# A change to a kernel

A Trainium2 kernel in raw Bass. Each change is traced through the code before it is run; then its result is given, and at the end why.

## The kernel

This version passes the check below. Parts that the changes do not touch are left out, as marked.

~~~python
from contextlib import ExitStack
import concourse.bass as bass
from concourse import mybir
F32 = mybir.dt.float32
F32R = mybir.dt.float32r
BF16 = mybir.dt.bfloat16
I32 = mybir.dt.int32
U32 = mybir.dt.uint32
ALU = mybir.AluOpType
ACT = mybir.ActivationFunctionType
AX = mybir.AxisListType.X
P = 128
D = 128
SEQ = 256
# ... lines 15 to 34 left out
        self.eng, self.sem, self.base, self.n = eng, sem, base, 0
# ... lines 36 to 39 left out
class Stage:
# ... lines 41 to 43 left out
    def sb(self, name, shape, dt=F32):
        return self.ctx.enter_context(self.nc.sbuf_tensor(name, shape, dt))
    def bank(self, name, banks=1):
        return self.ctx.enter_context(self.nc.psum_tensor(name, [P, 512 * banks], F32))
    def sem(self, name):
        s = self.nc.alloc_semaphore(name)
        self.sems.append(s)
        return s
# ... lines 52 to 59 left out
def sparse_constants(nc, ctx, G):
    C = {}
    C["before"] = ctx.enter_context(nc.sbuf_tensor("before", [P, P], BF16))
    C["ones"] = ctx.enter_context(nc.sbuf_tensor("ones", [P, P], BF16))
    C["ids"] = ctx.enter_context(nc.sbuf_tensor("ids", [P, 2, NTT], F32))
    C["rank"] = ctx.enter_context(nc.sbuf_tensor("rank", [P, E], F32))
    C["eidx"] = ctx.enter_context(nc.sbuf_tensor("eidx", [P, E], F32))
    C["ebase"] = ctx.enter_context(nc.sbuf_tensor("ebase", [P, E], F32))
    C["thr"] = ctx.enter_context(nc.sbuf_tensor("thr", [P, CAP // TILE], F32))
    C["kidx"] = ctx.enter_context(nc.sbuf_tensor("kidx", [P, NTAB], F32))
    C["krow"] = ctx.enter_context(nc.sbuf_tensor("krow", [P, NTAB], F32))
    C["slot"] = ctx.enter_context(nc.sbuf_tensor("slot", [P, TILE // P], F32))
    C["e_one"] = ctx.enter_context(nc.sbuf_tensor("e_one", [P, E], F32))
# ... lines 73 to 88 left out
    G["XBUF"] = nc.dram_tensor("xbuf", (E * CAP, ROWW), F32, kind="Internal").ap()
    G["YBUF"] = nc.dram_tensor("ybuf", (2 * NTOK, D), F32, kind="Internal").ap()
class Router:
    def __init__(self, nc, st, tag, G, kind, tiles):
        self.G, self.gelu, self.T, self.K = G, kind == "gelu", tiles, G[kind]
        sb, sem = (lambda n, s, d=F32: st.sb(f"{tag}_{n}", s, d)), (lambda n: st.sem(f"{tag}_{n}"))
# ... lines 95 to 113 left out
    def first_max(self, dve, n):
        self.at(dve, n, 1)
        dve.reduce_max(self.r1[:, :], self.lg[:, :, :], AX).then_inc(self.route_step, 1)
# ... lines 117 to 123 left out
    def first_lowest(self, dve, n):
        self.at(dve, n, 4)
        dve.reduce_max(self.r2[:, :], self.o1[:, :, :], AX).then_inc(self.route_step, 1)
# ... lines 127 to 129 left out
    def others(self, dve, n):
        self.at(dve, n, 6)
        dve.scalar_tensor_tensor(self.o2[:, :, :], self.oh[:, :, 0, :], -3e38, self.lg[:, :, :], ALU.mult, ALU.add).then_inc(self.route_step, 1)
    def second_max(self, dve, n):
        self.at(dve, n, 7)
        dve.reduce_max(self.r3[:, :], self.o2[:, :, :], AX).then_inc(self.route_step, 1)
# ... lines 136 to 142 left out
    def second_lowest(self, dve, n):
        self.at(dve, n, 10)
        dve.reduce_max(self.r2[:, :], self.o1[:, :, :], AX).then_inc(self.route_step, 1)
# ... lines 146 to 151 left out
    def counted(self, dve, n):
        dve.wait_ge(self.m_ready, n + 1)
        dve.reduce_sum(self.Msum[:, :], self.Mb[:, :, :].rearrange("p t e -> p e t"), AX).then_inc(self.route_step, 1)
    def prefix(self, pe, n, out):
# ... lines 156 to 158 left out
        for t in range(self.T - 1):
            pe.matmul(pos[:, t + 1:self.T, :], C["ones"][:, :], self.Mb[:, t:t + 1, :].to_broadcast([P, self.T - 1 - t, E]), start=False, stop=False, skip_group_check=True)
# ... lines 161 to 168 left out
    def places(self, dve, n):
        self.at(dve, n, 15)
        dve.reduce_sum(self.dstf[:, :, :], self.prod[:, :, :, :], AX).then_inc(self.route_step, 1)
# ... lines 172 to 178 left out
def sparse_expert_stage(nc, tag, kind, G, w):
    X, ident, C, XBUF, YBUF = G["X"], G["ident"], G["C"], G["XBUF"], G["YBUF"]
# ... lines 181 to 193 left out
    sb, sem = (lambda n, s, d=F32: st.sb(f"{tag}_{n}", s, d)), (lambda n: st.sem(f"{tag}_{n}"))
# ... lines 195 to 205 left out
    e2, S, den = [sb(n, [P, NTT]) for n in ("e2", "S", "den")]
# ... lines 207 to 254 left out
    with st.block() as block:
# ... lines 256 to 377 left out
        def _(dve):
# ... lines 379 to 444 left out
            ch(dve.reduce_sum(cE[:, :], cmp_[:, :, :], AX))
# ... lines 446 to 457 left out
            ch(dve.reduce_sum(expk[:, :], pk[:, :, :], AX))
            ch(dve.reduce_sum(rowk[:, :], ge[:, :, :], AX))
# ... lines 460 to 467 left out
            ch(dve.reduce_sum(remk[:, :], pk[:, :, :], AX))
# ... lines 469 to 522 left out
            ch(dve.reduce_sum(S[:, :], l2[:, :, :], AX))
# ... lines 524 to 566 left out
        def _(pe):
            def turn(b):
# ... lines 569 to 574 left out
                for t in range(TPB):
                    last = pe.transpose(bank[:, t * P:(t + 1) * P], xs[0][:, b * TPB + t, 0:D], ident[:, :])
# ... lines 577 to 629 left out
            def tile_turn(k):
# ... lines 631 to 634 left out
                for h in range(HT):
                    last = pe.transpose(xtb[:, h * P:(h + 1) * P], xr[r][:, h, 0:D], ident[:, :])
# ... lines 637 to 672 left out
def make_globals(nc, ctx):
    G = {}
    G["X"] = ctx.enter_context(nc.sbuf_tensor("X", [P, NT, D], F32))
    G["ident"] = ctx.enter_context(nc.sbuf_tensor("ident", [P, P], F32))
# ... lines 677 to 694 left out
def init_globals(nc, G, x):
# ... lines 696 to 699 left out
    X, ident, C = G["X"], G["ident"], G["C"]
    xs = G["xs"]
    with st.block() as block:
# ... lines 703 to 727 left out
        def _(pool):
            small = dict(allow_small_or_imprecise_dtypes=True)
            pool.memset(ident[:, :], 0.0)
# ... lines 731 to 734 left out
            pool.affine_select(out=ident[:, :], in_=ident[:, :], compare_op=ALU.not_equal, fill=1.0, base=0,
# ... lines 736 to 748 left out
            pool.iota(C["slot"][:, :], [[P, TILE // P]], base=0, channel_multiplier=1, **small)
    st.close()
def gelu_args(a):
    return {k: a[f"L0_ffn_{k}"] for k in ("gate_w", "gate_b", "sh_w1", "sh_b1", "sh_w2", "sh_b2", "ew1", "eb1", "ew2", "eb2")} | {"eps": 1e-5}
def swiglu_args(a):
    return {"gate_w": a["L1_ffn_router_w"], "norm_w": a["L1_ffn_norm2_w"], "eps": 1e-6} | {k: a["L1_ffn_" + k] for k in ("sh_gate", "sh_up", "sh_down", "e_gate", "e_up", "e_down")}
def attention_stage(nc, tag, kind, G, w):
    X, Y, ident = G["X"], G.get("Y"), G["ident"]
    diff, full, masked = kind == "diff", kind == "full", kind != "full"
    NMAP, QUAD, NQ = 16, 4, 4
    DH, DV = (16, 32) if diff else (8, 8)
    GR = 32
    NTL = NMAP * GR // P
    NV = NMAP // 2 if diff else NMAP
    VW = NV * DV
    NC = VW // P
    OV = DV + 1
    VG = 64 if diff else 32
    NS = 2 if diff else 1
    PW = 384 if masked else 512
    SCALE = float(DH) ** -0.5
    XS = X[:, :, :].rearrange("p (s t) d -> p s t d", t=TPS)
    YS = Y[:, :, :].rearrange("p (s t) d -> p s t d", t=TPS) if full else None
    S0 = PAD // TPS
    st = Stage(nc)
    sb, sem = (lambda n, s, d=F32: st.sb(f"{tag}_{n}", s, d)), (lambda n: st.sem(f"{tag}_{n}"))
    spare, spare2 = sb("spare", [P, 1]), sb("spare2", [P, 1])
    epst = sb("epst", [P, 4])
    stats, mv = sb("stats", [P, TPS, 6]), sb("mv", [P, TPS, 2])
    rs, rs2, rs3 = sb("rs", [P, TPS]), sb("rs2", [P, TPS]), sb("rs3", [P, TPS])
    half, epsr = sb("half", [P, 32]), sb("epsr", [P, TPS])
    nil, inv_dv, eps_dv = sb("nil", [P, TPS]), sb("inv_dv", [P, 16]), sb("eps_dv", [P, 16])
    xn = sb("xn", [P, TPS, D])
    xT = sb("xT", [P, SEQ])
    split = not diff
    QT = F32R if split else F32
    Q1 = [sb(f"Q1_{k}", [P, NTL * SEQ], QT) for k in range(2)]
    K1 = [sb(f"K1_{k}", [P, NTL * SEQ], QT) for k in range(2)]
    Q2 = [sb(f"Q2_{k}", [P, SEQ], QT) for k in range(2)]
    MROW = 3 * DH if split else DH
    if diff:
        Qr, Kr = [[sb(f"{n}r_{k}", [P, NTL * SEQ], F32R) for k in range(2)] for n in "QK"]
    QS, KS = (Qr, Kr) if diff else (Q1, K1)
    if split:
        high, low = sb("high", [P, 512], F32R), sb("low", [P, 512], F32R)
    V = [sb(f"V_{k}", [P, TPS, NV, VG]) for k in range(2)]
    Pm = [sb(f"Pm{k}", [P, QUAD, PW]) for k in range(2)]
    OT = sb("OT", [P, NS * SEQ])
    padm = [sb(f"padm{k}", [P, TPS, QUAD, GR]) for k in range(2)]
    O = sb("O", [P, TPS, NMAP, OV])
    rec = sb("rec", [P, TPS, NMAP])
    ctx = sb("ctx", [P, TPS, VW])
    cT = sb("cT", [P, NC * SEQ])
    credit = sb("credit", [P, 16])
    mean_next, rs_next = [G[n][:, :].rearrange("p (s t) -> p s t", t=TPS) for n in ("mean", "rs")]
    stats_next, mv_next, var_next, eps_next = sb("stats_next", [P, TPS, 6]), sb("mv_next", [P, TPS, 2]), sb("var_next", [P, TPS]), sb("eps_next", [P, TPS])
    sq_next = sb("sq_next", [P, TPS])
    if full:
        squares_next, ssq_next, inv_d = sb("squares_next", [P, TPS, D]), sb("ssq_next", [P, TPS]), sb("inv_d", [P, TPS])
    if diff:
        T2 = sb("T2", [P, TPS, NMAP, DV])
        Dd = sb("Dd", [P, TPS, NV, DV])
        ss, sm, sm2, rr = [sb(n, [P, TPS * NV]) for n in ("ss", "sm", "sm2", "rr")]
        lamr = sb("lamr", [P, 4, NV * DH])
        lamp = sb("lamp", [P, 2, NV * DH])
        lams, lame, econst = sb("lams", [P, 2 * NV]), sb("lame", [P, 2 * NV]), sb("econst", [P, 2 * NV])
        wmap = sb("wmap", [P, NV, 2])
    raw = sb("raw", [P, 2 * NMAP * DH])
    wqk = None if split else [sb(f"w{n}", [P, NTL * P]) for n in "qk"]
    wv, wo = sb("wv", [P, VW]), sb("wo", [P, NC * D])
    rows, colc = sb("rows", [P, QUAD]), sb("colc", [P, 1])
# ... lines 820 to 826 stand in the diff
    w_in, qkv_in, c_pool, w_step, started = sem("w_in"), sem("qkv_in"), sem("c_pool"), sem("w_step"), sem("started")
    mv_ready, rstd_ready, xhat_ready, xn_ready = [sem(n) for n in ("mv_ready", "rstd_ready", "xhat_ready", "xn_ready")]
    misc_full, misc_read = sem("misc_full"), sem("misc_read")
    s_psum, s_free, pool_chain = sem("s_psum"), sem("s_free"), sem("pool_chain")
    t_psum, t_free, p_used, o_free = sem("t_psum"), sem("t_free"), sem("p_used"), sem("o_free")
    ot_read, ob_full, mt_full, mt_read = sem("ot_read"), sem("ob_full"), sem("mt_full"), sem("mt_read")
    v_step = sem("v_step")
    o_set, p_set, p_filled, p_masked = sem("o_set"), sem("p_set"), sem("p_filled"), sem("p_masked")
    norm_chain, ss_ready, rr_ready, ctx_ready = sem("norm_chain"), sem("ss_ready"), sem("rr_ready"), sem("ctx_ready")
    ss_mean, stat_step = sem("ss_mean"), sem("stat_step")
    next_step, mv_next_ready, next_chain, rs_next_ready = sem("next_step"), sem("mv_next_ready"), sem("next_chain"), sem("rs_next_ready")
    RA = 1 if diff else 0
    if split:
        before = ["T", "D", "QK0", "QK1", "QK2", "QK3", "V", "T1", "D1"]
        order = ["QK0", "QK1", "QK2", "V", "QK3", "T", "ctxT", "y", "D"]
        routed_order = ["RT0", "QK0", "QK1", "QK2", "V", "QK3", "T", "RT1", "ctxT", "y", "D"]
    else:
        before = ["T", "QK0", "QK1", "QK2", "QK3", "V", "T1", "QK0n"]
        order = ["QK1", "QK2", "V", "QK3", "T", "ctxT", "QK0", "y"]
        routed_order = ["QK1", "RT0", "QK2", "V", "QK3", "T", "ctxT", "RT1", "QK0", "y"]
    NM, NMR, N0 = len(order), len(routed_order), len(before)
    lead = {n: k for k, n in enumerate(before)}
    NP = NSEQ // 2
    def offset(i, p):
        if isinstance(i, int):
            extra = min(max(i - 1, 0), EARLY) * (NMR - NM)
            return N0 + i * 2 * NM + p * NM + extra
        return N0 + i * (NM + NMR) - (NMR - NM) + p * NM
    def use(i, p, name):
        starts = p == 1 and (not isinstance(i, int) or 1 <= i <= EARLY)
        return offset(i, p) + (routed_order if starts else order).index(name)
    def bank_of(i, p, name):
        starts = p == 1 and (not isinstance(i, int) or 1 <= i <= EARLY)
        return shared[(N0 + p * NM + (routed_order if starts else order).index(name)) % 2]
    def keys(t):
        if masked:
            return slice(P, 3 * P) if t == 0 else slice(0, P)
        return slice(t * SEQ, (t + 1) * SEQ)
    lead_bank = {n: shared[k % 2] for k, n in enumerate(before)}
# ... lines 866 to 872 stand in the diff
                 (1, 0, 0): ("taken", "places", "place")}
        PLACE, NORM = (1, 0), {(1, 0, 1): 0, (1, 3, 0): 1}
    else:
        RSLOT = {(0, 0, 0): ("first_max",), (0, 0, 1): ("first_gaps", "first_ranks"), (0, 2, 0): ("first_lowest", "first_choice"),
                 (0, 3, 0): ("others", "second_max"), (1, 0, 0): ("second_gaps",), (1, 0, 1): ("second_ranks", "second_lowest", "second_choice", "chosen"),
                 (1, 1, 0): ("counted", "taken"), (1, 2, 0): ("places", "place")}
        PLACE, NORM = (1, 1), {} if full else {(0, 3, 0): 0, (1, 2, 0): 1}
    FIRST_SEND = 4 * NQ + 5 if diff else 6 * NQ
    SENDS = (1, 1, 2, 0) if full else (1, 0, 2, 1)
    sent, R = w["sent"], w["next"]
    RSRC = X if R == "gelu" else Y
    RXS = [a[:, :, :].rearrange("p (s t) c -> p s t c", t=TPS) for a in G["xs"]]
    RL2 = G["l2"][:, :, :].rearrange("p (b t) e -> p b t e", t=TPB)
    RD2 = G["d2"][:, :].rearrange("p (b t) -> p b t", t=TPB)
    RDST = G["dst"][:, :, :].rearrange("p (b t) c -> p b t c", t=TPB)
    RSRCS = RSRC[:, :, :].rearrange("p (s t) d -> p s t d", t=TPS)
    route = Router(nc, st, tag, G, R, TPB)
    rxT = sb("rxT", [P, BLK])
    rlp = mbank[:, SEQ:SEQ + TPB * E]
    if "clear" in w:
        zero, zero_set = sb("zero", [P, 16 * ROWW]), sem("zero_set")
        CLEARS = E * CAP // P // 16
    rxn_ready, rcopy_ready = sem("rxn_ready"), sem("rcopy_ready")
    NROOT = 5 if full else 1
    NNORM = 5 if diff else 1
    NWIN = 16 * (1 + (4 + P // DV if diff else 0) + (1 if full else 0))
    with st.block() as block:
        @block.sync
        def _(sp):
            n = NMAP * DH
            sp.dma_start(raw[:, 0:n], w["wq"]).then_inc(qkv_in, 16)
            sp.dma_start(raw[:, n:2 * n], w["wk"]).then_inc(qkv_in, 16)
            sp.dma_start(wv[:, :], w["wv"]).then_inc(qkv_in, 16)
            if diff:
                for k, name in enumerate(("lambda_q1", "lambda_q2", "lambda_k1", "lambda_k2")):
                    sp.dma_start(lamr[:, k, :], w[name].rearrange("h d -> (h d)").unsqueeze(0).to_broadcast([P, NV * DH])).then_inc(w_in, 16)
                for k in range(P // DV):
                    sp.dma_start(outsc[k * DV:(k + 1) * DV, :], w["rms_scale"].rearrange("(p a) -> p a", a=1)).then_inc(w_in, 16)
            if full:
                sp.dma_start(insc[:, :], w["norm_w"].rearrange("(p a) -> p a", a=1)).then_inc(w_in, 16)
            sp.dma_start(wo[:, :].rearrange("p (c d) -> p c d", d=D), w["wo"].rearrange("(c p) d -> p c d", p=P)).then_inc(w_in, 16)
            if "clear" in w:
                load_rest(sp, G, w["x"])
                load_constants(sp, G, w["gelu"], w["swiglu"])
                sp.wait_ge(w_in, NWIN)
                sp.wait_ge(G["x_rest"], 16)
                sp.wait_ge(G["consts_in"], G["consts"])
                sp.wait_ge(zero_set, 1)
                flat = G["XBUF"].rearrange("(p r) c -> p (r c)", p=P)
                for k in range(CLEARS):
                    sp.dma_start(flat[:, k * 16 * ROWW:(k + 1) * 16 * ROWW], zero[:, :]).then_inc(G["rows_zero"], 16)
                sp.wait_ge(G["rows_zero"], 16 * CLEARS)
        @block.gpsimd
        def _(pool):
            def root(b):
                pool.wait_ge(mv_ready, b + 1)
                if full and b > 0:
                    pool.wait_ge(xn_ready, b)
                ch = Chain(pool, pool_chain, b * NROOT)
                ch(pool.tensor_tensor(rs2[:, :], mv[:, :, 1], epst[:, 0:mv.shape[1]], ALU.add))
                last = pool.tensor_tensor(rs[:, :], rs2[:, :], half[:, 0:TPS], ALU.pow)
                if full:
                    ch(last)
                    ch(pool.tensor_tensor(rs2[:, :], rs[:, :], rs[:, :], ALU.mult))
                    ch(pool.tensor_tensor(rs3[:, :], rs2[:, :], mv[:, :, 1], ALU.mult))
                    ch(pool.tensor_tensor(rs2[:, :], rs3[:, :], epsr[:, :], ALU.add))
                    last = pool.tensor_tensor(rs3[:, :], rs2[:, :], half[:, 0:TPS], ALU.pow)
                last.then_inc(rstd_ready, 1)
            NNEXT = 2 if full else 1
            def next_root(b):
                s = b + S0 - 2
# ... lines 944 to 971 left out
            if masked:
                pool.memset(mf[:, :, :], 0.0)
# ... lines 974 to 978 left out
            if masked:
                pool.affine_select(out=mf[:, 0:2, :], in_=mf[:, 0:2, :],
# ... lines 981 to 1023 left out
            for b in range(NSEQ):
                for g in range(NQ):
                    n = b * NQ + g
                    if masked:
# ... lines 1028 to 1050 left out
                    if masked:
# ... lines 1052 to 1073 left out
        def _(act):
# ... lines 1075 to 1081 left out
            def dense(m, n, misc):
                act.wait_ge(misc_full, m + 1)
                act.activation(high[:, :], misc[:, :], ACT.Identity).then_inc(dense_high, 1)
# ... lines 1085 to 1097 left out
            def exp(n, h, r):
# ... lines 1099 to 1102 left out
                act.activation(Pm[r][:, j:j + 2, :], tbank[:, :].rearrange("p (j k) -> p j k", j=2)[:, :, 0:PW], ACT.Exp, scale=SCALE).then_inc(t_free, 1)
# ... lines 1104 to 1115 left out
            act.activation(Pm[1][:, :, :].rearrange("p j (c k) -> p (j c) k", k=P), ident[:, :].unsqueeze(1).to_broadcast([P, QUAD * PW // P, P]),
# ... lines 1117 to 1182 left out
                            x_turned(use(i, p, "T"), bank_of(i, p, "T"))
                        else:
                            if starts and p == 1 and not split:
                                route_turned(i - 1, 1, use(i, p, "RT1"), bank_of(i, p, "RT1"))
                            if split:
                                dense(use(i, p, "D"), b + 2, bank_of(i, p, "D"))
                            else:
                                quads(use(i, p, "QK0"), 0, p, bank_of(i, p, "QK0"))
                        if ends and p == 0 and g == 0:
                            route_copied(i - 2, 1)
            pair(0, False, False)
            act.wait_ge(G["consts_in"], G["consts"])
            pair(1, True, False)
            for i in range(2, NP - 1):
                pair(i, True, True)
            pair(NP - 1, False, True)
            products(NSEQ * NQ)
            context(NSEQ * NQ, 3, None)
            ctx_turned(NEND, tail_bank[0])
            if full:
                squares_of_next(NSEQ, NEND)
                squares_of_next(NSEQ + 1, NEND + 2)
        @block.vector
        def _(dve):
            for j, s in enumerate([s_free, t_free, p_used, o_free, mt_read, rs_next_ready] + [p_masked] * masked):
                dve.memset(credit[:, j:j + 1], 0.0).then_inc(s, 1)
            def stat(b):
                if full and b > 2:
                    dve.wait_ge(xhat_ready, b)
                for t in range(TPS):
                    last = dve.bn_stats(stats[:, t, :], XS[:, b + S0, t, :])
                last.then_inc(stat_step, 1)
                dve.wait_ge(stat_step, b + 1)
                dve.memset(spare[:, :], 0.0)
                for t in range(TPS):
                    last = dve.bn_aggr(mv[:, t, :], stats[:, t, :])
                last.then_inc(mv_ready, 1)
            def norm(b):
                dve.wait_ge(rstd_ready, b + 1)
                for t in range(TPS):
                    last = dve.tensor_scalar(YS[:, b + S0, t, :] if full else xn[:, t, :], XS[:, b + S0, t, :], mv[:, t, 0:1], rs[:, t:t + 1], ALU.subtract, ALU.mult)
                last.then_inc(xhat_ready if full else xn_ready, 1)
            def norm2(b):
                dve.wait_ge(xhat_ready, b + 1)
                for t in range(TPS):
                    last = dve.tensor_scalar(xn[:, t, :], YS[:, b + S0, t, :], rs3[:, t:t + 1], None, ALU.mult)
                last.then_inc(xn_ready, 1)
            dve.memset(G["Mrun"][:, :], 0.0)
            if "clear" in w:
                dve.wait_ge(G["x_first"], 16)
            stat(0)
            def dense_low(m, n, misc):
                dve.wait_ge(dense_high, n + 1)
                dve.wait_ge(misc_read, m)
                dve.tensor_tensor(low[:, :], misc[:, :], high[:, :].bitcast(F32), ALU.subtract).then_inc(misc_read, 1)
            if not split:
                for n in range(2):
                    last = dve.memset(wqk[n][:, :], 0.0)
                last.then_inc(w_step, 1)
            norm(0)
            if full:
                norm2(0)
            dve.wait_ge(c_pool, 2)
            dve.reduce_sum(colc[:, :], rows[:, :], AX)
            if not split:
                dve.wait_ge(w_step, 1)
            dve.wait_ge(qkv_in, 48)
            for n in range(0 if split else 2):
                dve.tensor_copy(wqk[n][:, :].rearrange("p (h g) -> p h g", g=GR)[:, :, 0:DH],
                                raw[:, n * NMAP * DH:(n + 1) * NMAP * DH].rearrange("p (h d) -> p h d", d=DH))
            dve.memset(credit[:, 13:14], 0.0).then_inc(started, 1)
# ... lines 1254 to 1261 stand in the diff
            dve.memset(O[:, :, :, :], 1.0)
            dve.wait_ge(v_step, 1)
            for k in range(2):
                last = dve.memset(V[k][:, :, :, DV:OV], 1.0)
            last.then_inc(o_set, 1)
            def top(n, h, r, lead_in=False):
                dve.wait_ge(s_psum, n * 2 + h + 1)
                if h == 0 and not lead_in:
# ... lines 1270 to 1278 stand in the diff
                last.then_inc(s_free, 1)
            def with_max(n, g, q, read=None):
                dve.wait_ge(mt_full, n + 1)
                if read:
                    read()
                dve.tensor_tensor(Q2[g % 2][:, :], Q1[q][:, g * SEQ:(g + 1) * SEQ].bitcast(F32), mbank[:, 0:SEQ], ALU.add).then_inc(mt_read, 1)
            def reciprocals(k):
                dve.wait_ge(o_free, k * NQ + 2)
                dve.reciprocal(rec[:, :, :], O[:, :, :, DV]).then_inc(norm_chain, 1)
            def weights(k):
                dve.wait_ge(norm_chain, k * NNORM + 1)
                dve.tensor_tensor(rec[:, :, :], rec[:, :, :], wmap[:, :, :].rearrange("p h s -> p (h s)").unsqueeze(1).to_broadcast([P, TPS, NMAP]), ALU.mult).then_inc(norm_chain, 1)
                dve.wait_ge(norm_chain, k * NNORM + 2)
                dve.tensor_tensor(T2[:, :, :, :], O[:, :, :, 0:DV], rec[:, :, :].unsqueeze(3).to_broadcast([P, TPS, NMAP, DV]), ALU.mult).then_inc(norm_chain, 1)
            def difference(k):
                tv = T2[:, :, :, :].rearrange("p t (h s) d -> p (t h) s d", s=2)
                dve.wait_ge(norm_chain, k * NNORM + 3)
                dve.tensor_tensor(dv_, tv[:, :, 0, :], tv[:, :, 1, :], ALU.add).then_inc(norm_chain, 1)
            def squares(k):
                dve.wait_ge(norm_chain, k * NNORM + 4)
                dve.tensor_tensor(T2[:, 0, :, :], dv_, dv_, ALU.mult).then_inc(norm_chain, 1)
            def square_sums(k):
                dve.wait_ge(norm_chain, k * NNORM + 5)
                dve.reduce_sum(ss[:, :], T2[:, 0, :, :], AX).then_inc(ss_ready, 1)
            def context(k):
                if diff:
                    dve.wait_ge(rr_ready, k + 1)
                    dve.tensor_tensor(ctx[:, :, :].rearrange("p t (h d) -> p (t h) d", d=DV), dv_,
                                      rr[:, :].unsqueeze(2).to_broadcast([P, TPS * NV, DV]), ALU.mult).then_inc(ctx_ready, 1)
                else:
                    dve.wait_ge(norm_chain, k + 1)
                    dve.tensor_tensor(ctx[:, :, :].rearrange("p t (h d) -> p t h d", d=DV), O[:, :, :, 0:DV],
                                      rec[:, :, :].unsqueeze(3).to_broadcast([P, TPS, NMAP, DV]), ALU.mult).then_inc(ctx_ready, 1)
            def add_y(k, m, misc):
                dve.wait_ge(misc_full, m + 1)
                dve.wait_ge(misc_read, m)
                y = misc[:, 0:SEQ].rearrange("p (t d) -> p t d", d=D)
                dst = YS if full else XS
                dve.tensor_tensor(dst[:, k + S0 - 1, :, :], y, dst[:, k + S0 - 1, :, :], ALU.add).then_inc(misc_read, 1)
            def next_stat(b, settled):
                s = b + S0 - 2
                dve.wait_ge(misc_read, settled)
                dve.memset(spare2[:, :], 0.0)
                for t in range(TPS):
                    last = dve.bn_stats(stats_next[:, t, :], (YS if full else XS)[:, s, t, :])
                last.then_inc(next_step, 1)
                dve.wait_ge(rs_next_ready, b + 1)
                dve.wait_ge(next_step, b + 1)
                dve.memset(spare[:, :], 0.0)
                for t in range(TPS):
                    last = dve.bn_aggr(mv_next[:, t, :], stats_next[:, t, :])
                last.then_inc(mv_next_ready, 1)
            if diff:
                dv_ = Dd[:, :, :, :].rearrange("p t h d -> p (t h) d")
                steps = {(1, 0): (reciprocals, weights), (1, 1): (difference, squares), (2, 0): (square_sums, norm), (2, 1): (context,)}
                steps |= {(0, 0): (next_stat,), (0, 1): (stat,)}
            else:
                steps = {(0, 1): (next_stat,), (1, 0): (reciprocals,), (1, 1): (context, norm), (2, 1): (stat,)}
                if full:
                    steps = {(1, 0): (reciprocals,), (2, 1): (stat,)}
# ... lines 1339 to 1344 stand in the diff
                    if (n, h) == (0, 0):
                        norm(1)
                        if full:
                            norm2(1)
            if split:
                dense_low(lead["D1"], 1, lead_bank["D1"])
                stat(2)
            if diff:
                dve.wait_ge(w_in, NWIN)
                dve.tensor_scalar(outsc[:, :], outsc[:, :], 1.0 - 0.8, None, ALU.mult)
                dve.tensor_tensor(lamp[:, :, :], lamr[:, 0:2, :], lamr[:, 2:4, :], ALU.mult).then_inc(w_step, 1)
                dve.memset(wmap[:, :, 0:1], 1.0)
                dve.wait_ge(w_step, 2)
                dve.reduce_sum(lams[:, :], lamp[:, :, :].rearrange("p a (h d) -> p (a h) d", d=DH), AX).then_inc(w_step, 1)
            with_max(0, 0, 0)
            if diff:
                dve.wait_ge(c_pool, 3)
                dve.tensor_tensor(lamp[:, 0, 0:NV], lame[:, NV:2 * NV], lame[:, 0:NV], ALU.subtract).then_inc(w_step, 1)
                dve.wait_ge(w_step, 4)
                dve.tensor_scalar(wmap[:, :, 1], lamp[:, 0, 0:NV], 0.8, None, ALU.subtract)
            if "clear" in w:
                dve.wait_ge(G["x_rest"], 16)
            def route_norm(q):
                dve.wait_ge(rs_next_ready, q + 4)
                for t in range(TPS):
                    last = dve.tensor_scalar(RXS[0][:, q, t, 0:D], RSRCS[:, q + S0, t, :], mean_next[:, q + S0, t:t + 1], rs_next[:, q + S0, t:t + 1], ALU.subtract, ALU.mult)
                last.then_inc(rxn_ready, 1)
            def route_part(key, n):
                for part in RSLOT.get(key, ()):
                    if part == "first_max":
                        route.first_max(dve, n)
                    elif part == "first_gaps":
                        route.first_gaps(dve, n, RL2[:, n, :, :])
                    elif part == "first_ranks":
                        route.first_ranks(dve, n)
                    elif part == "first_lowest":
                        route.first_lowest(dve, n)
                    elif part == "first_choice":
                        route.first_choice(dve, n)
                    elif part == "others":
                        route.others(dve, n)
                    elif part == "second_max":
                        route.second_max(dve, n)
                    elif part == "second_gaps":
                        route.second_gaps(dve, n, RD2[:, n, :])
                    elif part == "second_ranks":
                        route.second_ranks(dve, n)
                    elif part == "second_lowest":
                        route.second_lowest(dve, n)
                    elif part == "second_choice":
                        route.second_choice(dve, n)
                    elif part == "chosen":
                        route.chosen(dve, n)
                    elif part == "counted":
                        route.counted(dve, n)
                    elif part == "taken":
                        route.taken(dve, n, True)
                    elif part == "places":
                        route.places(dve, n)
                    else:
                        route.place(dve, n, RDST[:, n, :, :])
            def pair(i, starts, ends):
                for p in range(2):
                    b = i * 2 + p
                    for g in range(NQ):
                        n = b * NQ + g
                        top(n + 2, 0, g % 2)
                        read = None
                        if ends and (p, g) == (0, 0):
                            read = lambda: route.read_logits(dve, i - 2, rlp)
                        elif ends and (p, g) == PLACE:
                            read = lambda: route.read_places(dve, i - 2, rlp)
                        with_max(n + 1, (g + 1) % NQ, p if g < NQ - 1 else 1 - p, read)
                        for half_ in range(2):
                            if half_:
                                top(n + 2, 1, g % 2)
                            for step in steps.get((g, half_), ()):
                                if step is next_stat:
                                    step(b, offset(i, p))
                                elif step is not stat or not isinstance(b, int) or b + ahead[stat] < NSEQ + 2:
                                    step(b + ahead.get(step, 0))
                            if starts and (p, g, half_) in NORM:
                                route_norm(2 * (i - 1) + NORM[p, g, half_])
                            if ends:
                                route_part((p, g, half_), i - 2)
                    add_y(b, use(i, p, "y"), bank_of(i, p, "y"))
                    if split:
                        dense_low(use(i, p, "D"), b + 2, bank_of(i, p, "D"))
            pair(0, False, False)
            dve.wait_ge(G["consts_in"], G["consts"])
            pair(1, True, False)
            for i in range(2, NP - 1):
                pair(i, True, True)
            pair(NP - 1, False, True)
            for key in sorted(steps):
                for step in steps[key]:
                    if step is next_stat:
                        step(NSEQ, NEND)
                    elif step not in ahead:
                        step(NSEQ)
            add_y(NSEQ, NEND + 1, tail_bank[1])
            if not full:
                next_stat(NSEQ + 1, NEND + 2)
        @block.tensor
        def _(pe):
            def free_bank(m):
                if not isinstance(m, int) or m > 1:
                    pe.wait_ge(misc_read, m - 1)
            def turn(b, m, misc):
                free_bank(m)
                pe.wait_ge(xn_ready, b + 1)
                for t in range(TPS):
                    last = pe.transpose(misc[:, t * P:(t + 1) * P], xn[:, t, :], ident[:, :])
                last.then_inc(misc_full, 1)
            def project_dense(m, misc, turned):
                free_bank(m)
                pe.wait_ge(misc_read, turned + 1)
                for n in range(2):
                    last = pe.matmul(misc[:, n * SEQ:(n + 1) * SEQ], raw[:, n * P:(n + 1) * P], xT[:, :], start=True, stop=True)
                last.then_inc(misc_full, 1)
            def project(m, k, misc, turned=None):
                free_bank(m)
                if split:
                    if turned is not None:
                        pe.wait_ge(misc_read, turned + 1)
                    part = slice(k % 2 * SEQ, (k % 2 + 1) * SEQ)
                    for r in range(2):
                        c = (k // 2 * 2 + r) * P
                        lo = c + (0 if k % 2 else 8)
                        pe.matmul(misc[:, r * SEQ:(r + 1) * SEQ], G["spread"]["k" if k % 2 else "q"][:, c:c + P], high[:, part], start=True, stop=False)
                        last = pe.matmul(misc[:, r * SEQ:(r + 1) * SEQ], G["spread"]["one"][:, lo:lo + P], low[:, part], start=False, stop=True)
                    last.then_inc(misc_full, 1)
                    return
                if turned is not None:
                    pe.wait_ge(misc_read, turned + 1)
                for r in range(2):
                    c = (k // 2 * 2 + r) * P
                    last = pe.matmul(misc[:, r * SEQ:(r + 1) * SEQ], wqk[k % 2][:, c:c + P], xT[:, :], start=True, stop=True)
                last.then_inc(misc_full, 1)
            def values(m, misc):
                free_bank(m)
# ... lines 1486 to 1499 stand in the diff
                for k in range(2):
                    r = slice((2 - 2 * h + k) * GR, (3 - 2 * h + k) * GR)
                    last = pe.matmul(tbank[:, k * 512 + keys(t).start:k * 512 + keys(t).stop], K1[q][r, c + t * P:c + (t + 1) * P], Q2[g % 2][r, q0:SEQ],
                                     start=True, stop=True)
                return last
            def scores(n, h, g, q, first=False):
                pe.wait_ge(s_free, n * 2 + h + 1)
                if not first:
# ... lines 1508 to 1516 stand in the diff
                    score_t(h, g, q, 0)
                score(h, gs, qs, 1).then_inc(s_psum, 1)
                if not first:
                    score_t(h, g, q, 1).then_inc(t_psum, 1)
            def weigh(n, g, q):
                pe.wait_ge(p_masked if masked else t_free, n * 2 + 1)
                pe.wait_ge(o_free, n + 1)
                for s in range(TPS):
                    q0 = P if masked and s == 1 else 0
                    for h in range(QUAD // NS):
                        last = pe.matmul(obank[h * VG:(h + 1) * VG, 0:NS * SEQ].rearrange("p (s q) -> p s q", s=NS)[:, :, q0:],
                                         V[q][:, s, g * QUAD // NS + h, :], Pm[g % 2][:, h * NS:(h + 1) * NS, keys(s)],
                                         start=s == 0, stop=True, skip_group_check=s > 0, tile_position=(0, h * VG))
                last.then_inc(p_used, 1)
            def turn_back(n):
                pe.wait_ge(ot_read, n + 1)
                for c in range(NS * TPS):
                    last = pe.transpose(obank[:, c * P:(c + 1) * P], OT[:, c * P:(c + 1) * P], ident[:, :])
                last.then_inc(ob_full, 1)
            def turn_max(n, r):
                pe.wait_ge(mt_read, n + 1)
                pe.wait_ge(s_free, n * 2 + 3)
                for t in range(TPS):
                    last = pe.transpose(mbank[:, t * P:(t + 1) * P], padm[r][:, t, :, :].rearrange("p r g -> p (r g)"), ident[:, :])
                last.then_inc(mt_full, 1)
            def turn_ctx(k, m, misc):
                free_bank(m)
                pe.wait_ge(ctx_ready, k + 1)
                for c in range(NC):
                    for t in range(TPS):
                        last = pe.transpose(misc[:, (c * TPS + t) * P:(c * TPS + t + 1) * P], ctx[:, t, c * P:(c + 1) * P], ident[:, :])
                last.then_inc(misc_full, 1)
            def project_out(m, misc, turned):
                free_bank(m)
                pe.wait_ge(misc_read, turned + 1)
                for t in range(TPS):
                    for c in range(NC):
                        last = pe.matmul(misc[:, t * D:(t + 1) * D], cT[:, c * SEQ + t * P:c * SEQ + (t + 1) * P], wo[:, c * D:(c + 1) * D],
                                         start=c == 0, stop=c == NC - 1)
                last.then_inc(misc_full, 1)
            turn(0, lead["T"], lead_bank["T"])
            pe.wait_ge(started, 1)
            if split:
                project_dense(lead["D"], lead_bank["D"], lead["T"])
            project(lead["QK0"], 0, lead_bank["QK0"], lead["D" if split else "T"])
            project(lead["QK1"], 1, lead_bank["QK1"])
            project(lead["QK2"], 2, lead_bank["QK2"])
            pe.wait_ge(p_set, 1)
            pe.wait_ge(p_filled, 1)
            pe.wait_ge(o_set, 1)
            pe.wait_ge(misc_read, lead["QK1"] + 1)
            scores(0, 0, 0, 0, first=True)
            project(lead["QK3"], 3, lead_bank["QK3"])
            scores(0, 1, 0, 0, first=True)
            values(lead["V"], lead_bank["V"])
            scores(1, 0, 1, 0, first=True)
            turn(1, lead["T1"], lead_bank["T1"])
            turn_max(0, 0)
            scores(1, 1, 1, 0, first=True)
            if split:
                project_dense(lead["D1"], lead_bank["D1"], lead["T1"])
            else:
                project(lead["QK0n"], 0, lead_bank["QK0n"], lead["T1"])
            def route_turn(j, h, m, misc):
                free_bank(m)
                pe.wait_ge(rxn_ready, 2 * j + h + 1)
                for t in range(TPS):
                    last = pe.transpose(misc[:, t * P:(t + 1) * P], RXS[0][:, 2 * j + h, t, 0:D], ident[:, :])
                last.then_inc(misc_full, 1)
            def route_logits(turned):
# ... lines 1587 to 1655 left out
def single_head_stage(nc, tag, G, w):
    X, ident = G["X"], G["ident"]
# ... lines 1658 to 1661 left out
    sb, sem = (lambda n, s, d=F32: st.sb(f"{tag}_{n}", s, d)), (lambda n: st.sem(f"{tag}_{n}"))
# ... lines 1663 to 1678 left out
    with st.block() as block:
# ... lines 1680 to 1735 left out
        def _(dve):
# ... lines 1737 to 1755 left out
            def maxima(b, q):
                dve.wait_ge(s_psum, b + 1)
                dve.reduce_max(m[:, :], scb[q][:, :].rearrange("p (t k) -> p t k", t=TPS), AX).then_inc(m_ready, 1)
# ... lines 1759 to 1793 left out
        def _(pe):
            def turn(b):
                pe.wait_ge(xn_ready, b + 1)
                for t in range(TPS):
                    last = pe.transpose(xb[:, t * P:(t + 1) * P], xn[:, t, :], ident[:, :])
# ... lines 1799 to 1818 left out
            def step(b, p, ahead=2):
                pe.wait_ge(p_ready, b + 1)
                for k in range(TPS):
                    for t in range(TPS):
                        last = pe.transpose(ptb[:, k * SEQ + t * P:k * SEQ + (t + 1) * P], Pm[:, t, k * P:(k + 1) * P], ident[:, :])
# ... lines 1824 to 1846 left out
def recurrence_stage(nc, tag, G, w):
    X, Y, ident, GT, VT = G["X"], G["Y"], G["ident"], G["GT"], G["VT"]
# ... lines 1849 to 1853 left out
    sb, sem = (lambda n, s, d=F32: st.sb(f"{tag}_{n}", s, d)), (lambda n: st.sem(f"{tag}_{n}"))
# ... lines 1855 to 1883 left out
    with st.block() as block:
# ... lines 1885 to 1995 left out
        def _(dve):
# ... lines 1997 to 2095 left out
            for k, s in enumerate((gate_done, v_done, m_ready, x_done)):
# ... lines 2097 to 2152 left out
        def _(pe):
            pe.wait_ge(w_in, 32)
            def turn(b, ready, full):
                pe.wait_ge(ready, b + 1)
                for t in range(TPB):
                    last = pe.transpose(xb[:, t * P:(t + 1) * P], xn[:, t, :], ident[:, :])
# ... lines 2159 to 2239 left out
def network(nc, a, out):
    Stage.closed = []
    with ExitStack() as ctx:
# ... lines 2243 to 2248 left out
        G["Y"] = ctx.enter_context(nc.sbuf_tensor("Y", [P, NT, D], F32))
# ... lines 2250 to 2278 left out
~~~

## The check

Each version is built for the chip and then run in the instruction-level simulator with its race detector on. The run must end, and the outputs must be finite and agree with the reference within bounds. A version can fail by a data race, a semaphore race, a deadlock, NaN or inf, wrong values, a read of memory that it has not written, or a refusal by the build. The simulator fills memory that was never written with NaN and refuses most reads of bytes that still belong to an earlier tile.

## Change 1, to the kernel above

~~~diff
--- before.py
+++ after.py
@@ -820,7 +820,7 @@
     insc, outsc = sb("insc", [P, 1]), sb("outsc", [P, 1])
     if masked:
         mf = Pm[0][:, :, :].rearrange("p j k -> p (j k)")[:, 0:2 * P].rearrange("p (c k) -> p c k", k=P)
-        identb, maskS = sb("identb", [P, P], BF16), sb("maskS", [P, 2, P], BF16)
+        mask3, masked_s = sb("mask3", [P, 3 * P]), [sb(f"masked_s{k}", [P, 2, 2, PW], BF16) for k in range(2)]
     sbank, tbank = st.bank(f"{tag}_s", 2), st.bank(f"{tag}_t", 2)
     shared = [st.bank(f"{tag}_misc{k}") for k in range(2)]
     mbank, obank = st.bank(f"{tag}_mt"), st.bank(f"{tag}_ot")
@@ -866,7 +866,7 @@
     NEND = offset(NP, 0)
     assert NM % 2 == NMR % 2
     tail_bank = [shared[NEND % 2], shared[(NEND + 1) % 2]]
-    dense_high = sem("dense_high")
+    dense_high, mask_set = sem("dense_high"), sem("mask_set")
     if diff:
         RSLOT = {(0, 0, 0): ("first_max", "first_gaps"), (0, 0, 1): ("first_ranks", "first_lowest", "first_choice", "others"),
                  (0, 3, 0): ("second_max", "second_gaps", "second_ranks"), (0, 3, 1): ("second_lowest", "second_choice", "chosen", "counted"),
@@ -1254,8 +1254,10 @@
             if split:
                 dense_low(lead["D"], 0, lead_bank["D"])
             if masked:
-                dve.tensor_copy(identb[:, :], ident[:, :])
-                dve.tensor_copy(maskS[:, :, :], mf[:, 0:2, :])
+                dve.memset(mask3[:, P:2 * P], 0.0)
+                for c in (0, 2):
+                    last = dve.tensor_copy(mask3[:, c * P:(c + 1) * P], mf[:, 0, :])
+                last.then_inc(mask_set, 1)
             for k in range(2):
                 dve.memset(V[k][:, :, :, DV:VG], 0.0)
             dve.memset(V[1][:, :, :, 0:DV], 0.0).then_inc(v_step, 1)
@@ -1270,9 +1272,10 @@
                     dve.wait_ge(mt_full, n - 1)
                 tops = padm[r][:, :, 2 * h:2 * h + 2, MROW]
                 if masked:
-                    two = sbank[:, :].rearrange("p (j k) -> p j k", j=2)
-                    dve.reduce_max(tops[:, 0, :], two[:, :, 0:P], AX)
-                    last = dve.reduce_max(tops[:, 1, :], two[:, :, P:PW], AX)
+                    for j in range(2):
+                        for t, (c, width) in enumerate(((0, P), (P, SEQ))):
+                            last = dve.tensor_tensor_reduce(masked_s[r][:, h, j, c:c + width], sbank[:, j * 512 + c:j * 512 + c + width], mask3[:, c:c + width],
+                                                            1.0, -3e38, ALU.add, ALU.max, tops[:, t, j:j + 1])
                 else:
                     last = dve.reduce_max(tops.rearrange("p t j -> p j t"),
                                           sbank[:, :].rearrange("p (j t k) -> p j t k", j=2, t=TPS), AX)
@@ -1339,6 +1342,8 @@
             ahead = {stat: 2 if diff else 3, norm: 2, norm2: 2}
             dve.wait_ge(misc_full, lead["T"] + 1)
             stat(1)
+            if masked:
+                dve.wait_ge(mask_set, 1)
             for n in range(2):
                 for h in range(2):
                     top(n, h, n, lead_in=True)
@@ -1486,14 +1491,12 @@
                 for t in range(TPS):
                     last = pe.matmul(misc[:, t * VW:(t + 1) * VW], xT[:, t * P:(t + 1) * P], wv[:, :], start=True, stop=True)
                 last.then_inc(misc_full, 1)
-            def mask(k):
-                pe.matmul(sbank[:, k * 512:k * 512 + PW].rearrange("p (c k) -> p c k", k=P)[:, 0::2, :], identb[:, :], maskS[:, :, :], start=True, stop=True)
             def score(h, g, q, t):
                 c, nk, o = g * SEQ, P if masked and t == 0 else SEQ, P if masked and t else t * SEQ
                 for k in range(2):
                     r = slice((2 * h + k) * GR, (2 * h + k + 1) * GR)
                     last = pe.matmul(sbank[:, k * 512 + o:k * 512 + o + nk], QS[q][r, c + t * P:c + (t + 1) * P], KS[q][r, c:c + nk],
-                                     start=not masked, stop=True, skip_group_check=masked)
+                                     start=True, stop=True)
                 return last
             def score_t(h, g, q, t):
                 c, q0 = g * SEQ, P if masked and t else 0
@@ -1508,9 +1511,6 @@
                     pe.wait_ge(t_free, (n - 2) * 2 + h + 1)
                     if h == 0:
                         pe.wait_ge(mt_read, n)
-                if masked:
-                    for k in range(2):
-                        mask(k)
                 gs, qs = (g, q) if first else ((g + 2) % NQ, q if g < 2 else 1 - q)
                 score(h, gs, qs, 0)
                 if not first:
~~~

### Trace

1. The hunks, in order:
   - Buffers: `identb` and `maskS` (BF16) go. `mask3` [P, 384] F32 and two `masked_s` [P, 2, 2, PW] BF16 come, for masked kinds only.
   - Semaphore: `mask_set` is added.
   - DVE setup: the two copies become a memset and two copies into `mask3`, with an increment of `mask_set`.
   - `top`: two `reduce_max` calls become four `tensor_tensor_reduce` calls over `sbank`, `mask3` and `masked_s[r]`, writing `tops`.
   - DVE lead-in: `wait_ge(mask_set, 1)` is added before the first `top`.
   - PE: `mask(k)` goes, and `score` always has `start=True` with no `skip_group_check`.
   - `scores`: the loop over `mask(k)` goes.

2. Space. `mask3` is 384*4 = 1536 B. Each `masked_s` is 2*2*384*2 = 3072 B, so the pair is 6144 B. Removed are 256 B and 512 B. Growth is 6912 B per partition in the masked stages. The sizes of `X`, `xs`, `l2`, `zero` and others depend on constants in left-out lines, so the total cannot be formed.

3. Does `mask3` have the layout of the scores? In `score`, masked t=0 has o = 0 and nk = 128, so it covers columns 0:128 against keys 0:128. At t=1, o = P = 128 and nk = 256, so it covers columns 128:384 against keys 0:256. The diagonal blocks are therefore 0:128 and 256:384, and columns 128:256 are wholly visible. `mask3[:, P:2 * P]` is 0.0, and c in (0, 2) fills 0:128 and 256:384. The old matmul with `[:, 0::2, :]` put `maskS` in those two blocks, through an identity, so out[q, k] was mask[q, k]. The direct add has the same orientation. The old version used `mf[:, 1, :]` for the second block and the new one uses `mf[:, 0, :]`. The pattern of the `affine_select` is cut off, but both blocks are the same triangle (queries 128..255 against keys 128..255 differ only by equal offsets), so a correct mask has them equal.

4. Who writes `mf`, and can it be overwritten before the read? `mf` is a view of `Pm[0]`. Pool writes it, and DVE waits with `dve.wait_ge(c_pool, 2)` before this point, in the same place as for the old copy. The next writer of `Pm[0]` is either left-out Pool code or the exp. The old reads came before the `v_step` memset in the DVE stream, and so do the new ones. The exp comes behind `t_psum`, which needs `with_max`, which is behind the tops. The copies keep their position relative to every DVE increment, so the order of those writes against the read does not change.

5. Is `mask3` complete before DVE reads it? The Trainium skill warns that back-to-back DVE instructions do not make a read after write safe. The writes end in `last.then_inc(mask_set, 1)`. The increment is on the second copy. The skill calls the VectorE queue strict FIFO, and the memset and first copy are older in it. `dve.wait_ge(mask_set, 1)` stands before the loop `for n in range(2)` whose body calls `top`. One increment and one wait per masked stage: no other increment can meet it, and `mask_set` is not touched for the full kind. A deadlock is impossible here, since DVE passes the increment before it reaches the wait.

6. The new instruction, first trip n=0, h=0, r=0:
   - j=0, t=0: output `masked_s[0][:, 0, 0, 0:128]`, inputs `sbank[:, 0:128]` and `mask3[:, 0:128]`, result `tops[:, 0, 0:1]`.
   - j=0, t=1: columns 128:384, result `tops[:, 1, 0:1]`.
   - j=1: `sbank` 512:640 and 640:896, results `tops[:, 0, 1:2]` and `tops[:, 1, 1:2]`.

   The four results cover `tops` [P, 2, 2] exactly, with the same (t, j) meaning as the old `tops[:, 0, :]` over j. All inputs are within the columns `score` wrote (0:384 of each bank), so no unwritten PSUM is read. Each instruction reads inside one bank.

7. Legality. In0 is PSUM, in1 is SBUF: at most one PSUM tensor input, as the skill asks. All operands start at partition 0, so there is no quadrant mismatch. The BF16 output is in SBUF, so the narrow-write rule of PSUM is not involved. The accumulator output is an F32 [P, 1] slice, and max is not a sum whose precision a low-precision check would guard. The arguments read as scale 1.0, seed -3e38, add, max, then the accumulator; the sequence is plausible, but its signature is not printed. Each causal row has its visible diagonal, so the seed never wins.

8. Could BF16 spoil values? The elementwise output is never read again. Even if the max were rounded, it goes through `padm`, `turn_max`, `mbank` and `with_max` into `Q2` as an offset. The same `Pm` feeds the numerator and the column of ones set by `V[k][:, :, :, DV:OV], 1.0`, so a small offset cancels under `reciprocals`. The unmasked `sbank` is used nowhere else in the printed lines: P comes from `tbank`, and its causal masking is announced through `p_masked`. Removing the mask from `sbank` therefore affects only the max, which now receives it on DVE.

9. Reuse of `masked_s`. Slots are (r, h, j, column range). Trip b=0, g=0 calls `top(2, 0, 0)`, reusing the slots of `top(0, 0, 0)`. Is that write after write ordered? `top` waits for `s_psum` ≥ 2*2+0+1 = 5. The fifth score group waited for `s_free` ≥ 5, which is one credit plus four finished tops, `top(0, 0)` among them. A middle trip, n+2 = 10, waits for `s_psum` 21, which needs `s_free` 21, that is 20 tops, covering `top(8, 0)`. The last trips have the same relation. Within one `top` the four ranges are disjoint. It closes.

10. `padm` writes against `turn_max`. `turn_max(0, 0)` waits for `s_free` 3: the credit plus both halves of n=0. The increment is on the last of the four instructions (j=1, t=1), and DVE is FIFO, so all four are in. The `mt_full` guard at h=0 before rewriting is unchanged.

11. The PE side. Without the mask, could `start=True` destroy something? Order in a bank: t=0 writes 0:128 and stops, then t=1 writes 128:384 with `start=True`. The skill says the first-matmul flag clears bits over the bank, not data, and no later matmul accumulates on 0:128. Each is a complete group, so both land intact, and dropping `skip_group_check` leaves no open group. With `start=False` gone, nothing depends on stale bits either.

12. PSUM conflicts. For k=0 and k=1 the row tiles differ, but the banks are 0 and 1 of `sbank`. The next h uses other row tiles in the same banks. Are these ordered? `pe.wait_ge(s_free, n * 2 + h + 1)` comes first, and that needs the previous top, which waited for `s_psum`. PE and DVE alternate on `sbank` through the same pair, so there is no collision. The removed `mask(k)` carried no wait or increment, so no count shifts.

13. Leftovers: `identb` and `maskS` appear in no other printed line. The loop names `t` and `c` in `top` shadow nothing used there.

14. Weighing. No ordering, coverage or value fault follows from the printed lines. What remains is the unformed space total with 6912 B more, and the unprinted signature of the reduce. The riskiest new access is the read of `mask3` by the first `tensor_tensor_reduce`; it is closed by `dve.wait_ge(mask_set, 1)`, and the slot reuse by the `s_psum`/`s_free` pair. The forecast is that the version passes.

Verdict before the run: it passes the check (chance of passing: 79 in 100).

### Result

The version passed the check. It also gave the right result on a Trainium2 chip.

## Why change 1 passed

A near version failed with a data race:

~~~text
RaceCondition: Single-core race (core 0)
WRITE(A1_masked_s) without proper synchronization with prior op WRITE(A1_masked_s) which is DVE instruction #51, but this WRITE is only synchronized with DVE instructions through #47.
[cut]
~~~

From that version to this one:

~~~diff
--- before.py
+++ after.py
@@ -821,5 +821,5 @@
     if masked:
         mf = Pm[0][:, :, :].rearrange("p j k -> p (j k)")[:, 0:2 * P].rearrange("p (c k) -> p c k", k=P)
-        mask3, masked_s = sb("mask3", [P, 3 * P]), sb("masked_s", [P, SEQ])
+        mask3, masked_s = sb("mask3", [P, 3 * P]), [sb(f"masked_s{k}", [P, 2, 2, PW], BF16) for k in range(2)]
     sbank, tbank = st.bank(f"{tag}_s", 2), st.bank(f"{tag}_t", 2)
     shared = [st.bank(f"{tag}_misc{k}") for k in range(2)]
@@ -1275,5 +1275,5 @@
                     for j in range(2):
                         for t, (c, width) in enumerate(((0, P), (P, SEQ))):
-                            last = dve.tensor_tensor_reduce(masked_s[:, 0:width], sbank[:, j * 512 + c:j * 512 + c + width], mask3[:, c:c + width],
+                            last = dve.tensor_tensor_reduce(masked_s[r][:, h, j, c:c + width], sbank[:, j * 512 + c:j * 512 + c + width], mask3[:, c:c + width],
                                                             1.0, -3e38, ALU.add, ALU.max, tops[:, t, j:j + 1])
                 else:
~~~

Each `top` now issues four `tensor_tensor_reduce` instructions in a row, with no wait between them. The easiest thing to break is their elementwise output, which nothing reads but which still counts as a write.

`masked_s[r][:, h, j, c:c + width]` gives the four disjoint ranges: 0:128 and 128:384 for j = 0, and the same for j = 1. The near version wrote `masked_s[:, 0:width]` every time, so columns 0:128 were written four times inside one `top`. Its message names WRITE against WRITE on `A1_masked_s`, with DVE #51 not covered and ordering only through #47. The message does not print the second instruction, but in the printed code only these reduces write `masked_s`, and the chain below orders every earlier `top`, so the pair is two of the reduces in one `top`.

Across tops, the new code is ordered by a chain. `top` waits for `s_psum` at n*2+h+1. PE reached that count only after `pe.wait_ge(s_free, n * 2 + h + 1)`, which is one credit plus all 2n+h earlier tops. Reuse at `top(2, 0, 0)` therefore follows four finished tops.

The mask read is held by `dve.wait_ge(mask_set, 1)`. The deciding rule comes from the message: on DVE, overlapping writes need synchronization even when issued in order. The Trainium skill's VectorE page states the kindred warning for a read after write, that the DRAIN does not make it safe.

The trace in hindsight. The forecast was right. Step 9 decided it: it tied reuse across tops to `s_psum` and `s_free`, and found the four ranges within one `top` disjoint, which is exactly where the near version failed. Recounted: 7680 B added less 768 B removed is 6912 B; `top(10, 0)` needs `s_psum` 21 and 20 finished tops. Step 3 guessed that `mf[:, 1, :]` equals `mf[:, 0, :]` from a cut-off `affine_select`, step 4 leaned on left-out Pool code, and step 7 guessed the argument order. The pass and the chip run settle the values and legality in practice, and the build settles the space doubt of step 2.

To carry over. When a plain reduce becomes a fused one that also writes an elementwise output, treat that unread output as a real write: check that back-to-back instructions write disjoint ranges, and that each later reuse is behind a semaphore chain covering the earlier write.
